# Linear attention with relative positions between group and batch normalisation

A Trainium2 kernel in raw Bass, and a series of changes to it. Each change is traced through the code, then its result is given.

The first block of the printed main part scales the weights and splits them into fp16 high and low parts. The second block loops over images with `Fori` and over the entries of `fills`: the tensor engine fills one of five PSUM banks by three-term matmuls, the scalar engine evacuates the high part (for "yh" the square), and the vector engine evacuates the remainder (for "yh" the whole value) and frees the bank. Meanwhile the tensor, scalar, vector and GpSimd engines form the softmax numerator, the context and the sums for the batch normalisation, and the sync queue loads `x` and stores q, y and the context to DRAM scratch. The last block reloads the scratch tensors, forms the output projection, adds the residual from `x_res` and stores the result. Inside the loops, the ordering between engines and DMAs comes from semaphores whose thresholds are counted per image, tile and bank fill.

## The inputs

The reference program's inputs, by name, type and shape:

~~~text
x: float32 [8, 256, 64, 64]
L0_conv_w_qkv: float32 [1536, 256]
L0_conv_w_out: float32 [256, 512]
L0_conv_b_out: float32 [256]
L0_conv_rel_rows: float32 [127, 64]
L0_conv_rel_columns: float32 [127, 64]
L0_conv_bn_gamma: float32 [64]
L0_conv_bn_beta: float32 [64]
~~~

## The kernel

This version passes the check below. Parts that the changes do not touch are left out, as marked.

~~~python
from contextlib import ExitStack
import concourse.bass as bass
from concourse import mybir
F32 = mybir.dt.float32
F16 = mybir.dt.float16
ALU = mybir.AluOpType
ACT = mybir.ActivationFunctionType
AX = mybir.AxisListType
P = 128
GN_EPS = 1e-5
BN_EPS = 1e-5
TINY = 1e-30
BANKS = 5
BANK = 512
YST = 2
YSQ = 2
def attention_kernel(nc, x, w_qkv_t, w_out_t, b_out, rel_rows_t, rel_cols_t, gamma, beta,
                     ident_in, group_in, parity_in, out):
    NB, C, H, W = x.shape
    CC = C // P
    DK = rel_rows_t.shape[0]
    HID = w_out_t.shape[0]
    HP = HID // P
    PIX = H * W
    HALF = W // 2
    NT = NB * HP
    NREL = 2 * W - 1
# ... lines 28 to 30 left out
    N_BN = float(NB * (HID // DK) * PIX)
    q_dram = nc.dram_tensor("q_scratch", (NT, 2, DK, 2, 2, H * HALF), F16, kind="Internal").ap()
    y_dram = nc.dram_tensor("y_scratch", (NT, 2, HALF, 2, H, DK), F32, kind="Internal").ap()
    c_dram = nc.dram_tensor("ctx_scratch", (NT, P, DK), F32, kind="Internal").ap()
    TERMS = ((0, 0), (0, 1), (1, 0))
    KV, Q, SX, YH = 2 * 8, 8, 8, 8
# ... lines 37 to 47 left out
    NF = len(fills)
# ... lines 49 to 51 left out
    with ExitStack() as top:
        def sb(name, shape, dt, c=top):
            return c.enter_context(nc.sbuf_tensor(name, list(shape), dt))
        def ps(name, shape, c=top):
            return c.enter_context(nc.psum_tensor(name, list(shape), F32))
        def sem(name, c=top):
            return c.enter_context(nc.semaphore(name))
# ... lines 59 to 91 left out
            def _(sp):
                sp.dma_start(w_f[:, :, :], w_qkv_t.rearrange("(a p) n -> p a n", p=P)).then_inc(s_ld, 16)
                sp.dma_start(wo_f[:, :, :], w_out_t.rearrange("(a p) n -> p a n", p=P)).then_inc(s_ld, 16)
                sp.dma_start(ident[:, :], ident_in[:, :]).then_inc(s_ld, 16)
                sp.dma_start(group[:, :], group_in[:, :]).then_inc(s_ld, 16)
                sp.dma_start(parity[:, :], parity_in[:, :]).then_inc(s_ld, 16)
                for g in range(2):
                    sp.dma_start(rel_in[g * 64:g * 64 + 64, 0, :], rel_rows_t[:, :]).then_inc(s_ld, 16)
                    sp.dma_start(rel_in[g * 64:g * 64 + 64, 1, :], rel_cols_t[:, :]).then_inc(s_ld, 16)
                sp.wait_ge(s_ld, 144)
            @block.gpsimd
            def _(pool):
                pool.wait_ge(s_mx, 4)
                pool.partition_all_reduce(scale_all[:, :], mx[:, :], P, bass.bass_isa.ReduceOp.max).then_inc(s_all, 1)
                pool.memset(minus_half[:, :], -0.5).then_inc(s_all, 1)
            @block.vector
            def _(dve):
                dve.memset(rr_f[:, :], 0.0).then_inc(s_zero, 1)
                dve.memset(rc_f[:, :], 0.0).then_inc(s_zero, 1)
                dve.memset(ones[:, :], 1.0)
                dve.wait_ge(s_ld, 144)
                dve.wait_ge(s_zero, 2)
                for g in range(2):
                    s = slice(g * 64, g * 64 + 64)
                    dve.tensor_copy(rr_f[s, g:2 * NREL:2], rel_in[s, 0, :]).then_inc(s_zero, 1)
                    dve.tensor_copy(rc_f[s, g:2 * NREL:2], rel_in[s, 1, :]).then_inc(s_zero, 1)
                dve.wait_ge(s_zero, 6)
                for n, t in enumerate((w_f[:, :, :], rr_f[:, :], rc_f[:, :], wo_f[:, :, :])):
                    axis = AX.XY if n in (0, 3) else AX.X
                    dve.tensor_reduce(mx[:, n:n + 1], t, axis, ALU.max,
                                      apply_absolute_value=True).then_inc(s_mx, 1)
                dve.wait_ge(s_all, 1)
                dve.tensor_scalar(scale_all[:, :], scale_all[:, :], TINY, None, ALU.max).then_inc(s_sc, 1)
                dve.wait_ge(s_sc, 1)
                dve.reciprocal(inv_all[:, :], scale_all[:, :]).then_inc(s_sc, 1)
                dve.tensor_tensor(factors[:, 1:2], scale_all[:, 0:1], scale_all[:, 0:1], ALU.mult).then_inc(s_sc, 1)
                dve.tensor_tensor(factors[:, 2:3], scale_all[:, 0:1], scale_all[:, 2:3], ALU.mult).then_inc(s_sc, 1)
                dve.wait_ge(s_sc, 4)
                dve.tensor_tensor(factors[:, 0:1], scale_all[:, 0:1], inv_all[:, 2:3], ALU.mult).then_inc(s_sc, 1)
                dve.tensor_tensor(factors[:, 1:2], factors[:, 1:2], scale_all[:, 1:2], ALU.mult).then_inc(s_sc, 1)
                dve.tensor_tensor(factors[:, 2:3], factors[:, 2:3], scale_all[:, 3:4], ALU.mult).then_inc(s_sc, 1)
                n = 7
                for src, hi, lo, k in ((w_f, w_hi, w_lo, 0), (rr_f, rr_hi, rr_lo, 1), (rc_f, rc_hi, rc_lo, 2)):
                    s, h, l = (t[:, :, :] if k == 0 else t[:, :] for t in (src, hi, lo))
                    dve.tensor_scalar(s, s, inv_all[:, k:k + 1], None, ALU.mult).then_inc(s_sc, 1)
                    dve.wait_ge(s_sc, n + 1)
                    dve.tensor_copy(h, s).then_inc(s_sc, 1)
                    dve.wait_ge(s_sc, n + 2)
                    dve.tensor_tensor(l, s, h, ALU.subtract).then_inc(s_sc, 1)
                    n += 3
                dve.wait_ge(s_sc, n)
        with p1, nc.Block() as block:
# ... lines 144 to 149 left out
            VW = P + 2
# ... lines 151 to 155 left out
            sx_lo = sb("sx_lo", [P, 2 * HALF, 2, H], F16, p1)
            yst = sb("yst", [P, YST, BANK], F32, p1)
            ysq = sb("ysq", [P, YSQ, BANK], F32, p1)
            kmax_halves = sb("kmax_halves", [P, 2, P], F32, p1)
            kmax = sb("kmax", [P, P], F32, p1)
            diag = sb("diag", [P, P], F32, p1)
            negmax = sb("negmax", [P, P], F32, p1)
            colmax = sb("colmax", [P, 1], F32, p1)
            cden = sb("cden", [P, 1], F32, p1)
            cst = sb("cst", [P, DK], F32, p1)
# ... lines 166 to 172 left out
            hi_done = sem("hi_done", p1)
            freed = sem("freed", p1)
            x_in = sem("x_in", p1)
            bn_done = sem("bn_done", p1)
# ... lines 177 to 179 left out
            x_hi_done = sem("x_hi_done", p1)
            x_lo_a = sem("x_lo_a", p1)
            x_lo_b = sem("x_lo_b", p1)
            kmax_done = sem("kmax_done", p1)
            small = sem("small", p1)
# ... lines 185 to 187 left out
            p_hi_done = sem("p_hi_done", p1)
            p_lo_done = sem("p_lo_done", p1)
            ctx_done = sem("ctx_done", p1)
            ctx_out = sem("ctx_out", p1)
            ctx_st = sem("ctx_st", p1)
            q_st = sem("q_st", p1)
            y_st = [sem(f"y_st{s}", p1) for s in range(YST)]
            sums = sem("sums", p1)
            init = sem("init", p1)
            NXC = 4
            XC = PIX // NXC
            NBN = 16 + 1 + 2 + 2 + 1 + 4 + 2
            def evacuated(b, key):
                return b * NF + (BANKS + 1 + pos[key])
            xh_kv = [t[:, :, :].rearrange("p c (k y) -> p c y k", y=HALF) for t in (x_hi, x_lo)]
            xh_q = [t[:, :, :].rearrange("p c (x g y) -> p c g x y", g=2, y=HALF) for t in (x_hi, x_lo)]
            w_kv = [t[:, :, HID:3 * HID].rearrange("p c (t n) -> p c t n", t=2) for t in (w_hi, w_lo)]
            @block.sync
            def _(sp):
                def load_x(index, nth):
                    sp.wait_ge(x_lo_a, nth * NXC)
                    sp.wait_ge(x_lo_b, nth * NXC)
                    for c in range(CC):
                        sp.dma_start(x_f[:, c, :], x_chunks[index, c]).then_inc(x_in, 16)
                load_x(0, 0)
                with sp.Fori(0, NB) as b:
                    load_x((b + 1) % NB, b + 1)
                    for hp in range(HP):
                        t = b * HP + hp
                        sp.wait_ge(freed, evacuated(b, ("q", hp, Q - 1)))
                        for part, src in enumerate((q_hi, q_lo)):
                            for g in range(2):
                                sp.dma_start(q_dram[t].rearrange("h d l g n -> l g d h n")[part, g],
                                             src[g * 64:g * 64 + 64, :, :, :].rearrange("p h x y -> p h (x y)")
                                             ).then_inc(q_st, 16)
                        for i in range(YH):
                            sp.wait_ge(freed, evacuated(b, ("yh", hp, i)))
                            for g in range(2):
                                sp.dma_start(
                                    y_dram[t, g, 4 * i:4 * i + 4].rearrange("y h x e -> x (y h) e"),
                                    yst[g * 64:g * 64 + 64, i % YST, :].rearrange("p (y e) -> p y e", e=DK)
                                    ).then_inc(y_st[i % YST], 16)
                        sp.wait_ge(ctx_out, t * 3 + 3)
                        sp.dma_start(c_dram[t], cst[:, :]).then_inc(ctx_st, 16)
                sp.wait_ge(q_st, 64 * NT)
                sp.wait_ge(ctx_st, 16 * NT)
                for s in range(YST):
                    sp.wait_ge(y_st[s], 32 * NT * YH // YST)
                sp.wait_ge(x_in, 16 * CC * (NB + 1))
            @block.tensor
            def _(pe):
                def pairs(outs, lhs, rhs, first, last, **kw):
                    for n, (a, m) in enumerate(TERMS):
                        mm = pe.matmul(outs, lhs[a], rhs[m], start=first and n == 0,
                                       stop=last and n == 2, **kw)
                    return mm
                def gn_groups(nth):
                    pe.wait_ge(bn_done, nth * NBN + 21)
                    pe.matmul(gn_ps[:, 0:4], group[:, :], mv[:, :, :].rearrange("p c k -> p (c k)"),
                              start=True, stop=True).then_inc(gn_sum, 1)
                gn_groups(0)
                with pe.Fori(0, NB) as b:
                    for n, (kind, hp, i) in enumerate(fills):
                        t = b * HP + hp
                        r = n % BANKS
                        pe.wait_ge(freed, b * NF + (n + 1))
                        if kind == "kv":
                            if hp == 0 and i == 0:
                                pe.wait_ge(x_lo_a, (b + 1) * NXC)
                                pe.wait_ge(x_lo_b, (b + 1) * NXC)
                            for j in range(2):
                                y2 = 2 * i + j
                                for c in range(CC):
# ... lines 261 to 273 left out
                        elif kind == "sx":
                            if i % 2 == 0:
                                pe.wait_ge(freed, evacuated(b, ("q", hp, i + 1)))
                            for j in range(8):
                                xx = 8 * i + j
# ... lines 279 to 281 left out
                        else:
                            if i == 0:
                                pe.wait_ge(freed, evacuated(b, ("sx", hp, SX - 1)))
                            for j in range(4):
                                y2 = 4 * i + j
# ... lines 287 to 289 left out
                                               [s[:, hp % 2, y2, h2 * 64:h2 * 64 + 64] for s in (v_hi, v_lo)],
                                               True, True)
                        mm.then_inc(filled, 1)
                        for h in range(HP):
                            if n == after_kv[h] + 2:
                                pe.wait_ge(kmax_done, (b * HP + h) * 3 + 3)
                                pe.transpose(small_ps[:, 0:P], kmax[:, :], ident[:, :]).then_inc(small, 1)
                            if n == after_kv[h] + 5:
                                pe.wait_ge(max_done, (b * HP + h) * 3 + 2)
                                pe.matmul(small_ps[:, P:2 * P], ones[:, :], diag[:, :],
                                          start=True, stop=True).then_inc(small, 1)
                        if (kind, i) == ("yh", YH - 1):
                            pe.wait_ge(p_lo_done, t * 4 + 4)
                            pe.wait_ge(ctx_out, t * 3)
                            for y2 in range(HALF):
                                for k, (a, m) in enumerate(TERMS):
                                    mm = pe.matmul(ctx_ps[:, 0:VW], (p_hi, p_lo)[a][:, y2, :],
                                                   (v_hi, v_lo)[m][:, hp % 2, y2, :],
                                                   start=(y2 == 0 and k == 0), stop=(y2 == HALF - 1 and k == 2))
                            mm.then_inc(ctx_done, 1)
                        if (kind, hp, i) == ("q", 2, 5):
                            gn_groups(b + 1)
            @block.scalar
            def _(act):
                def split_x(nth, c, piece):
                    act.wait_ge(x_norm, nth * 8 + c * NXC + piece + 1)
                    s = slice(piece * XC, piece * XC + XC)
                    act.activation(x_hi[:, c, s], x_f[:, c, s], ACT.Copy).then_inc(x_hi_done, 1)
                for m in range(8):
                    split_x(0, m // NXC, m % NXC)
                act.wait_ge(init, 4)
                with act.Fori(0, NB) as b:
                    for n, (kind, hp, i) in enumerate(fills):
                        t = b * HP + hp
                        src = bank[:, n % BANKS, :]
                        if kind == "kv" and i == 0:
                            act.wait_ge(p_lo_done, t * 4)
                        if kind == "q" and i == 0:
                            act.wait_ge(q_st, t * 64)
                        if kind == "yh":
                            act.wait_ge(sums, (t * YH + i) * 2 + 4)
                        act.wait_ge(filled, b * NF + (n + 1))
                        if kind == "kv":
                            v = src.rearrange("p (j t n) -> p j t n", j=2, t=2)
                            act.activation(k_f[:, 2 * i:2 * i + 2, :], v[:, :, 0, :], ACT.Copy)
                            act.activation(v_hi[:, hp % 2, 2 * i:2 * i + 2, 0:P], v[:, :, 1, :],
                                           ACT.Copy).then_inc(hi_done, 1)
                        elif kind == "q":
                            x0, h2 = (i // 2) * 16, i % 2
                            act.activation(q_hi[:, h2, x0:x0 + 16, :].rearrange("p x y -> p (x y)"), src,
                                           ACT.Copy).then_inc(hi_done, 1)
                        elif kind == "sx":
                            for g in range(2):
                                o = act.activation(sx_hi[:, :, g, 8 * i:8 * i + 8],
                                                   src.rearrange("p (x h) -> p h x", x=8),
                                                   ACT.Copy, scale=parity[:, g:g + 1])
                            o.then_inc(hi_done, 1)
                        else:
                            act.activation(ysq[:, i % YSQ, :], src, ACT.Square).then_inc(hi_done, 1)
                        for h in range(HP):
                            j = n - after_kv[h] - 8
                            if 0 <= j < 4:
                                c = (b * HP + h) * 4 + (j + 1)
                                act.wait_ge(shifted, c)
                                kk = k_f[:, 8 * j:8 * j + 8, :]
                                act.activation(kk, kk, ACT.Exp, scale=scale_all[:, 0:1]).then_inc(exp_done, 1)
                            j = n - after_kv[h] - 10
                            if 0 <= j < 4:
                                c = (b * HP + h) * 4 + (j + 1)
                                act.wait_ge(exp_done, c)
                                act.wait_ge(ctx_done, b * HP + h)
                                act.activation(p_hi[:, 8 * j:8 * j + 8, :], k_f[:, 8 * j:8 * j + 8, :],
                                               ACT.Copy).then_inc(p_hi_done, 1)
                        if kind in ("sx", "yh") and hp == HP - 1:
                            m = n - pos["sx", HP - 1, 0]
                            if m < 8:
                                split_x(b + 1, m // NXC, m % NXC)
            def context_out(dve, t):
                dve.wait_ge(ctx_done, t + 1)
                dve.wait_ge(ctx_st, t * 16)
                dve.reciprocal(cden[:, :], ctx_ps[:, P:P + 1]).then_inc(ctx_out, 1)
                dve.wait_ge(ctx_out, t * 3 + 1)
                for g in range(2):
                    s = slice(g * 64, g * 64 + 64)
                    dve.tensor_scalar(cst[s, :], ctx_ps[s, g * 64:g * 64 + 64], cden[s, 0:1], factors[s, 0:1],
                                      ALU.mult, ALU.mult).then_inc(ctx_out, 1)
            @block.vector
            def _(dve):
                dve.memset(v_hi[:, 0, :, P:VW], 1.0).then_inc(init, 1)
                dve.memset(v_hi[:, 1, :, P:VW], 1.0).then_inc(init, 1)
                dve.memset(v_lo[:, 0, :, P:VW], 0.0).then_inc(init, 1)
                dve.memset(v_lo[:, 1, :, P:VW], 0.0).then_inc(init, 1)
                dve.memset(colmax[:, :], 0.0).then_inc(freed, BANKS)
                def gn_stats(nth, k):
                    c, j = k // 8, k % 8
                    if k % 8 == 0:
                        dve.wait_ge(x_in, nth * 16 * CC + 16 * CC)
                    dve.bn_stats(bn6[:, c, j, :], x_f[:, c, j * 512:j * 512 + 512]).then_inc(bn_done, 1)
                def gn_channels(nth):
                    base = nth * NBN
                    dve.wait_ge(bn_done, base + 16)
                    dve.memset(spare[:, 0:2], 0.0).then_inc(bn_done, 1)
                    for c in range(CC):
                        dve.bn_aggr(mv[:, c, :], bn6[:, c, :, :].rearrange("p a b -> p (a b)")).then_inc(bn_done, 1)
                    dve.wait_ge(bn_done, base + 19)
                    for c in range(CC):
                        dve.scalar_tensor_tensor(mv[:, c, 1:2], mv[:, c, 0:1], mv[:, c, 0:1], mv[:, c, 1:2],
                                                 ALU.mult, ALU.add).then_inc(bn_done, 1)
                def gn_scale(nth):
                    base = nth * NBN + 21
                    dve.wait_ge(gn_sum, nth + 1)
                    dve.tensor_copy(gs[:, :, :].rearrange("p c k -> p (c k)"), gn_ps[:, 0:4]).then_inc(bn_done, 1)
                    dve.wait_ge(bn_done, base + 1)
# ... lines 403 to 408 left out
                    dve.tensor_scalar(rstd[:, :], rstd[:, :], GN_EPS, None, ALU.add).then_inc(bn_done, 1)
                def gn_bias(nth):
                    base = nth * NBN + 21
                    dve.wait_ge(gn_root, nth + 1)
                    dve.tensor_tensor(nbias[:, :], gs[:, :, 0], rstd[:, :], ALU.mult).then_inc(bn_done, 1)
                    dve.wait_ge(bn_done, base + 6)
                    dve.tensor_scalar(nbias[:, :], nbias[:, :], -1.0, None, ALU.mult).then_inc(bn_done, 1)
                def gn_apply(nth, k):
                    c, j = k // NXC, k % NXC
                    if k == 0:
                        dve.wait_ge(bn_done, nth * NBN + NBN)
                    s = x_f[:, c, j * XC:j * XC + XC]
                    dve.tensor_scalar(s, s, rstd[:, c:c + 1], nbias[:, c:c + 1],
                                      ALU.mult, ALU.add).then_inc(x_norm, 1)
                def split_x(nth, j):
                    dve.wait_ge(x_hi_done, nth * 8 + (j + 1))
                    s = slice(j * XC, j * XC + XC)
                    dve.tensor_tensor(x_lo[:, 0, s], x_f[:, 0, s], x_hi[:, 0, s], ALU.subtract).then_inc(x_lo_a, 1)
                for k in range(16):
                    gn_stats(0, k)
                gn_channels(0)
                gn_scale(0)
                gn_bias(0)
                for k in range(8):
                    gn_apply(0, k)
                for j in range(NXC):
                    split_x(0, j)
                with dve.Fori(0, NB) as b:
                    for n, (kind, hp, i) in enumerate(fills):
                        t = b * HP + hp
                        src = bank[:, n % BANKS, :]
                        if kind == "yh":
                            dve.wait_ge(y_st[i % YST], (t * (YH // YST) + i // YST) * 32)
                            dve.wait_ge(sums, (t * YH + i) * 2 + 4)
                        dve.wait_ge(hi_done, b * NF + (n + 1))
                        if kind == "kv":
                            v = src.rearrange("p (j t n) -> p j t n", j=2, t=2)
                            dve.tensor_tensor(v_lo[:, hp % 2, 2 * i:2 * i + 2, 0:P], v[:, :, 1, :],
                                              v_hi[:, hp % 2, 2 * i:2 * i + 2, 0:P], ALU.subtract).then_inc(freed, 1)
                            if i % 8 == 7:
                                j = i // 8
                                dve.tensor_reduce(kmax_halves[:, j, :],
                                                  k_f[:, 16 * j:16 * j + 16, :].rearrange("p y c -> p c y"),
                                                  AX.X, ALU.max).then_inc(kmax_done, 1)
                            if i == KV - 1:
# ... lines 454 to 460 left out
                        elif kind == "q":
                            x0, h2 = (i // 2) * 16, i % 2
                            dve.tensor_tensor(q_lo[:, h2, x0:x0 + 16, :].rearrange("p x y -> p (x y)"), src,
                                              q_hi[:, h2, x0:x0 + 16, :].rearrange("p x y -> p (x y)"),
                                              ALU.subtract).then_inc(freed, 1)
                            if (hp, i) == (2, 3):
                                gn_channels(b + 1)
                            if (hp, i) == (2, 7):
                                gn_scale(b + 1)
                        elif kind == "sx":
                            if (hp, i) == (2, 4):
                                gn_bias(b + 1)
                            for g in range(2):
                                s = slice(8 * i, 8 * i + 8)
                                o = dve.scalar_tensor_tensor(sx_lo[:, :, g, s],
                                                             src.rearrange("p (x h) -> p h x", x=8),
                                                             parity[:, g:g + 1], sx_hi[:, :, g, s],
                                                             ALU.mult, ALU.subtract)
                            o.then_inc(freed, 1)
                        else:
                            dve.tensor_copy(yst[:, i % YST, :], src).then_inc(freed, 1)
                        for h in range(HP):
                            th = b * HP + h
                            if n == after_kv[h] + 3:
                                dve.wait_ge(small, th * 2 + 1)
                                dve.tensor_reduce(colmax[:, :], small_ps[:, 0:P], AX.X, ALU.max,
                                                  negate=True).then_inc(max_done, 1)
                                dve.wait_ge(max_done, th * 3 + 1)
                                dve.tensor_scalar(diag[:, :], ident[:, :], colmax[:, 0:1], None,
                                                  ALU.mult).then_inc(max_done, 1)
                            if n == after_kv[h] + 6:
# ... lines 492 to 494 left out
                            if 0 <= j < 4:
                                dve.wait_ge(p_hi_done, th * 4 + (j + 1))
                                s = slice(8 * j, 8 * j + 8)
                                dve.tensor_tensor(p_lo[:, s, :], k_f[:, s, :], p_hi[:, s, :],
                                                  ALU.subtract).then_inc(p_lo_done, 1)
                        if (kind, i) == ("q", 4) and hp > 0:
                            context_out(dve, b * HP + (hp - 1))
                        if (kind, hp) in (("sx", HP - 1), ("yh", HP - 1)):
                            m = n - pos["sx", HP - 1, 0] - 1
                            if 0 <= m < NXC:
                                split_x(b + 1, m)
                    context_out(dve, b * HP + (HP - 1))
            @block.gpsimd
            def _(pool):
                def split_x(nth, j):
                    pool.wait_ge(x_hi_done, nth * 8 + (NXC + j + 1))
                    s = slice(j * XC, j * XC + XC)
                    pool.tensor_tensor(x_lo[:, 1, s], x_f[:, 1, s], x_hi[:, 1, s], ALU.subtract).then_inc(x_lo_b, 1)
                def gn_power(nth):
                    pool.wait_ge(bn_done, nth * NBN + 26)
                    pool.tensor_tensor(rstd[:, :], rstd[:, :], minus_half[:, 0:CC], ALU.pow).then_inc(gn_root, 1)
                def shift(t, j):
                    if j == 0:
                        pool.wait_ge(max_done, t * 3 + 3)
                    kk = k_f[:, 8 * j:8 * j + 8, :]
                    pool.tensor_tensor(kk, kk, negmax[:, :].unsqueeze(1).to_broadcast([P, 8, P]),
                                       ALU.add).then_inc(shifted, 1)
                def take_sums(b, hp, i):
                    u = (b * HP + hp) * YH + i
                    pool.wait_ge(freed, evacuated(b, ("yh", hp, i)))
                    pool.wait_ge(sums, u * 2 + 5)
                    pool.tensor_tensor(acc[:, 0, :], acc[:, 0, :], yst[:, i % YST, :], ALU.add).then_inc(sums, 1)
                    pool.wait_ge(sums, u * 2 + 6)
                    pool.tensor_tensor(acc[:, 1, :], acc[:, 1, :], ysq[:, i % YSQ, :], ALU.add).then_inc(sums, 1)
                pool.memset(acc[:, :, :], 0.0).then_inc(sums, 6)
                gn_power(0)
                for j in range(NXC):
                    split_x(0, j)
                with pool.Fori(0, NB) as b:
                    for hp in range(HP):
                        if hp > 0:
                            for i in range(YH - 2):
                                take_sums(b, hp - 1, i)
                        for j in range(4):
                            shift(b * HP + hp, j)
                        if hp > 0:
                            for i in range(YH - 2, YH):
                                take_sums(b, hp - 1, i)
                        if hp == 2:
                            gn_power(b + 1)
                    for j in range(NXC):
                        split_x(b + 1, j)
                    for i in range(YH):
                        take_sums(b, HP - 1, i)
        SY, RO, PR = 8, 8, CC * 8
        fills2 = [("sy", 0, i) for i in range(SY)]
        for hp in range(HP):
            for i in range(RO):
                if hp + 1 < HP:
                    fills2.append(("sy", hp + 1, i))
                fills2.append(("ro", hp, i))
        fills2 += [("pr", 0, i) for i in range(PR)]
        NF2 = len(fills2)
        assert NF2 % BANKS == 0
        pos2 = {f: n for n, f in enumerate(fills2)}
        YC = 4
        XY = H // YC
        XS = 4
        with ExitStack() as p2, nc.Block() as block:
# ... lines 564 to 576 left out
            cb_lo = sb("cb_lo", [P, 2, 2, DK], F16, p2)
            x_res = sb("x_res", [P, XS, BANK], F32, p2)
            bias = sb("bias", [P, CC], F32, p2)
            gam = sb("gam", [P, DK], F32, p2)
# ... lines 581 to 587 left out
            hi_done = sem("hi_done2", p2)
            freed = sem("freed2", p2)
            const_in = sem("const_in", p2)
            stat = sem("stat", p2)
# ... lines 592 to 596 left out
            c_in = sem("c_in", p2)
            x_in = [sem(f"xr_in{s}", p2) for s in range(XS)]
            y_norm = sem("y_norm", p2)
            yb_hi_done = sem("yb_hi_done", p2)
            yb_lo_done = sem("yb_lo_done", p2)
            cb_hi_done = sem("cb_hi_done", p2)
            cb_lo_done = sem("cb_lo_done", p2)
            out_st = [sem(f"out_st{s}", p2) for s in range(XS)]
            NSTAT = 12
            def done2(b, key):
                return b * NF2 + (NF2 + BANKS + 1 + pos2[key])
            @block.sync
            def _(sp):
                sp.dma_start(gam[:, :], gamma.unsqueeze(0).to_broadcast([P, DK])).then_inc(const_in, 16)
                sp.dma_start(bet[:, :], beta.unsqueeze(0).to_broadcast([P, DK])).then_inc(const_in, 16)
                sp.dma_start(bias[:, :], b_out.rearrange("(c p) -> p c", p=P),
                             allow_slow_non_contiguous=True).then_inc(const_in, 16)
                sp.dma_start(wo_f[:, :, :], w_out_t.rearrange("(a p) n -> p a n", p=P)).then_inc(const_in, 16)
                with sp.Fori(0, NB) as b:
                    for hp in range(HP):
                        t = b * HP + hp
                        if hp >= 2:
                            sp.wait_ge(freed, done2(b, ("ro", hp - 2, RO - 1)))
                        else:
                            sp.wait_ge(freed, b * NF2 + (BANKS + 1 + pos2["ro", hp + 2, RO - 1]))
                        sp.dma_start(q2[:, hp % 2, :, :, :, :].rearrange("p l g x y -> p (l g x y)"),
                                     q_dram[t].rearrange("h d l g n -> (h d) (l g n)")).then_inc(q_in[hp % 2], 16)
                        sp.wait_ge(cb_lo_done, t + 1)
                        sp.dma_start(c_f[:, :], c_dram[t]).then_inc(c_in, 16)
                        for c in range(YC):
                            sp.wait_ge(yb_lo_done, t * YC + (c + 1))
                            sp.dma_start(y_f[:, c, :, :].rearrange("p x e -> p (x e)"),
                                         y_dram[t].rearrange("g y h x e -> (g y h) (x e)")
                                         [:, c * XY * DK:(c + 1) * XY * DK]).then_inc(y_in[c], 16)
                    for u in range(PR):
                        m, nn = u % CC, u // CC
                        sp.wait_ge(out_st[u % XS], (b * (PR // XS) + u // XS) * 16)
                        sp.dma_start(x_res[:, u % XS, :], x_chunks[b, m][:, nn * BANK:(nn + 1) * BANK]
                                     ).then_inc(x_in[u % XS], 16)
                for s in range(XS):
                    sp.wait_ge(out_st[s], 16 * NB * PR // XS)
            @block.tensor
            def _(pe):
                pe.wait_ge(stat, 1)
                pe.matmul(small_ps[:, 0:2 * DK], ones[:, :], st[:, :, :].rearrange("p s e -> p (s e)"),
                          start=True, stop=True).then_inc(stat_ps, 1)
                pe.wait_ge(stat, NSTAT)
                with pe.Fori(0, NB) as b:
                    for n, (kind, hp, i) in enumerate(fills2):
                        t = b * HP + hp
                        r = n % BANKS
                        pe.wait_ge(freed, b * NF2 + (NF2 + n + 1))
                        if kind == "sy":
                            if i == 0:
                                pe.wait_ge(q_in[hp % 2], (b * 2 + (hp // 2 + 1)) * 16)
                            for j in range(8):
                                y = 8 * i + j
                                for k, (a, m) in enumerate(TERMS):
                                    mm = pe.matmul(bank[:, r, j * 64:j * 64 + 64],
                                                   (rc_hi, rc_lo)[a][:, 2 * (W - 1 - y):2 * (W - 1 - y) + P],
                                                   q2[:, hp % 2, m, y // HALF, :, y % HALF],
                                                   start=k == 0, stop=k == 2)
                        elif kind == "ro":
                            if i == 0:
                                pe.wait_ge(cb_lo_done, t + 2)
                                pe.wait_ge(freed, done2(b, ("sy", hp, SY - 1)))
                            if i % 2 == 0:
                                pe.wait_ge(yb_lo_done, t * YC + (YC + i // 2 + 1))
                            for k, (a, m) in enumerate(TERMS):
                                pe.matmul(bank[:, r, :], (cb_hi, cb_lo)[a][:, hp % 2, :, :].rearrange("p g e -> p (g e)"),
                                          q2[:, hp % 2, m, :, 8 * i:8 * i + 8, :].rearrange("p g x y -> p x g y"),
                                          start=k == 0, stop=False, skip_group_check=True)
                            for j in range(8):
                                xx = 8 * i + j
                                for k, (a, m) in enumerate(TERMS):
                                    mm = pe.matmul(bank[:, r, j * 64:j * 64 + 64],
                                                   (yb_hi, yb_lo)[a][:, xx, :, :].rearrange("p g e -> p (g e)"),
                                                   (sy_hi, sy_lo)[m][:, hp % 2, xx, :],
                                                   start=False, stop=(j == 7 and k == 2), skip_group_check=True)
                        else:
                            if i == 0:
                                pe.wait_ge(freed, done2(b, ("ro", HP - 1, RO - 1)))
                            m, nn = i % CC, i // CC
                            for h in range(HP):
                                for k, (a, mo) in enumerate(TERMS):
                                    mm = pe.matmul(bank[:, r, :], (wo_hi, wo_lo)[a][:, h, m * P:m * P + P],
                                                   (o_hi, o_lo)[mo][:, h, nn * BANK:(nn + 1) * BANK],
                                                   start=(h == 0 and k == 0), stop=(h == HP - 1 and k == 2))
                        mm.then_inc(filled, 1)
            @block.scalar
            def _(act):
                def split_context(t, hp):
                    act.wait_ge(c_in, t * 16 + 16)
                    for g in range(2):
                        s = slice(g * 64, g * 64 + 64)
                        o = act.activation(cb_hi[s, hp % 2, g, :], c_f[s, :], ACT.Copy)
                    o.then_inc(cb_hi_done, 1)
                def split_piece(t, c):
                    act.wait_ge(y_norm, t * (2 * YC) + (2 * c + 2))
                    for g in range(2):
                        o = act.activation(yb_hi[:, c * XY:(c + 1) * XY, g, :], y_f[:, c, :, :], ACT.Copy,
                                           scale=parity[:, g:g + 1])
                    o.then_inc(yb_hi_done, 1)
                def store(b, u):
                    m, nn = u % CC, u // CC
                    act.wait_ge(freed, done2(b, ("pr", 0, u)))
                    act.dma_start(out_chunks[b, m][:, nn * BANK:(nn + 1) * BANK],
                                  x_res[:, u % XS, :]).then_inc(out_st[u % XS], 16)
                act.wait_ge(const_in, 64)
                act.wait_ge(init, 4)
                with act.Fori(0, NB) as b:
                    split_context(b * HP, 0)
                    for n, (kind, hp, i) in enumerate(fills2):
                        t = b * HP + hp
                        if kind == "pr":
                            act.wait_ge(x_in[i % XS], (b * (PR // XS) + (i // XS + 1)) * 16)
                            act.activation(x_res[:, i % XS, :], x_res[:, i % XS, :], ACT.Identity,
                                           bias=bias[:, i % CC:i % CC + 1]).then_inc(hi_done, 1)
                            if i > 0:
                                store(b, i - 1)
                            continue
                        act.wait_ge(filled, b * NF2 + (n + 1))
                        src = bank[:, n % BANKS, :]
                        if kind == "sy":
                            act.activation(sy_hi[:, hp % 2, :, 8 * i:8 * i + 8],
                                           src.rearrange("p (y x) -> p x y", y=8), ACT.Copy).then_inc(hi_done, 1)
                            if hp == 0 and i % 2 == 1:
                                split_piece(t, i // 2)
                        else:
                            act.activation(o_hi[:, hp, i * BANK:(i + 1) * BANK], src, ACT.Copy).then_inc(hi_done, 1)
                            if hp + 1 < HP:
                                if i == 0:
                                    split_context(t + 1, hp + 1)
                                if i % 2 == 1:
                                    split_piece(t + 1, i // 2)
                    store(b, PR - 1)
            @block.vector
            def _(dve):
# ... lines 735 to 781 left out
                with dve.Fori(0, NB) as b:
                    split_context(b * HP, 0)
                    for n, (kind, hp, i) in enumerate(fills2):
# ... lines 785 to 787 left out
                        if kind == "sy":
                            s = slice(8 * i, 8 * i + 8)
                            dve.tensor_tensor(sy_lo[:, hp % 2, :, s], src.rearrange("p (y x) -> p x y", y=8),
                                              sy_hi[:, hp % 2, :, s], ALU.subtract).then_inc(freed, 1)
                            if hp == 0 and i % 2 == 1:
                                split_piece(t, i // 2)
                        elif kind == "ro":
                            s = slice(i * BANK, (i + 1) * BANK)
                            dve.tensor_tensor(o_lo[:, hp, s], src, o_hi[:, hp, s], ALU.subtract).then_inc(freed, 1)
                            if hp + 1 < HP:
                                if i == 0:
# ... lines 799 to 801 left out
                        else:
                            dve.wait_ge(filled, b * NF2 + (n + 1))
                            dve.scalar_tensor_tensor(x_res[:, i % XS, :], src, factors[:, 2:3],
                                                     x_res[:, i % XS, :], ALU.mult, ALU.add).then_inc(freed, 1)
            @block.gpsimd
            def _(pool):
                pool.wait_ge(stat, 7)
                pool.tensor_tensor(var[:, :], var[:, :], minus_half[:, :], ALU.pow).then_inc(root, 1)
                pool.wait_ge(stat, 11)
                with pool.Fori(0, NT) as t:
                    for c in range(YC):
                        yy = y_f[:, c, :, :]
                        pool.wait_ge(y_in[c], t * 16 + 16)
                        pool.tensor_tensor(yy, yy, y_mul[:, :].unsqueeze(1).to_broadcast([P, XY, DK]),
                                           ALU.mult).then_inc(y_norm, 1)
                        pool.wait_ge(y_norm, t * (2 * YC) + (2 * c + 1))
                        pool.tensor_tensor(yy, yy, y_add[:, :].unsqueeze(1).to_broadcast([P, XY, DK]),
                                           ALU.add).then_inc(y_norm, 1)
def kernel(x, L0_conv_w_qkv, L0_conv_w_out, L0_conv_b_out, L0_conv_rel_rows, L0_conv_rel_columns,
# ... lines 821 to 838 left out
    args = [nc.dram_tensor(n, a.shape, mybir.dt.from_np(a.dtype), kind="ExternalInput").ap()
            for n, a in arrays.items()]
    out = nc.dram_tensor("out", arrays["x"].shape, F32, kind="ExternalOutput").ap()
# ... lines 842 to 845 left out
~~~

## The check

Each version is built for the chip and then run in the instruction-level simulator with its race detector on. The run must end, and the outputs must be finite and agree with the reference within bounds. A version can fail by a data race (a PSUM bank conflict among them), a semaphore race, a deadlock, NaN or inf, wrong values, a read of memory that it has not written, or a refusal by the build. The simulator fills memory that was never written with NaN and refuses most reads of bytes that still belong to an earlier tile.

## Change 1, to the kernel above

This one passes the check and is taken as given; some later changes start from it.

~~~diff
--- before.py
+++ after.py
@@ -204,12 +204,18 @@
             w_kv = [t[:, :, HID:3 * HID].rearrange("p c (t n) -> p c t n", t=2) for t in (w_hi, w_lo)]
             @block.sync
             def _(sp):
+                first = 0
                 def load_x(index, nth):
-                    sp.wait_ge(x_lo_a, nth * NXC)
-                    sp.wait_ge(x_lo_b, nth * NXC)
+                    if nth is not first:
+                        sp.wait_ge(x_lo_a, nth * NXC)
+                        sp.wait_ge(x_lo_b, nth * NXC)
                     for c in range(CC):
                         sp.dma_start(x_f[:, c, :], x_chunks[index, c]).then_inc(x_in, 16)
-                load_x(0, 0)
+                sp.sem_inc(q_st, 64)
+                sp.sem_inc(ctx_st, 16)
+                for s in range(YST):
+                    sp.sem_inc(y_st[s], 32)
+                load_x(0, first)
                 with sp.Fori(0, NB) as b:
                     load_x((b + 1) % NB, b + 1)
                     for hp in range(HP):
@@ -227,12 +233,12 @@
                                     y_dram[t, g, 4 * i:4 * i + 4].rearrange("y h x e -> x (y h) e"),
                                     yst[g * 64:g * 64 + 64, i % YST, :].rearrange("p (y e) -> p y e", e=DK)
                                     ).then_inc(y_st[i % YST], 16)
-                        sp.wait_ge(ctx_out, t * 3 + 3)
+                        sp.wait_ge(ctx_out, t * 3 + 4)
                         sp.dma_start(c_dram[t], cst[:, :]).then_inc(ctx_st, 16)
-                sp.wait_ge(q_st, 64 * NT)
-                sp.wait_ge(ctx_st, 16 * NT)
+                sp.wait_ge(q_st, 64 * (NT + 1))
+                sp.wait_ge(ctx_st, 16 * (NT + 1))
                 for s in range(YST):
-                    sp.wait_ge(y_st[s], 32 * NT * YH // YST)
+                    sp.wait_ge(y_st[s], 32 * (NT * YH // YST + 1))
                 sp.wait_ge(x_in, 16 * CC * (NB + 1))
             @block.tensor
             def _(pe):
@@ -245,6 +251,7 @@
                     pe.wait_ge(bn_done, nth * NBN + 21)
                     pe.matmul(gn_ps[:, 0:4], group[:, :], mv[:, :, :].rearrange("p c k -> p (c k)"),
                               start=True, stop=True).then_inc(gn_sum, 1)
+                pe.sem_inc(ctx_done, 1)
                 gn_groups(0)
                 with pe.Fori(0, NB) as b:
                     for n, (kind, hp, i) in enumerate(fills):
@@ -299,8 +306,8 @@
                                 pe.matmul(small_ps[:, P:2 * P], ones[:, :], diag[:, :],
                                           start=True, stop=True).then_inc(small, 1)
                         if (kind, i) == ("yh", YH - 1):
-                            pe.wait_ge(p_lo_done, t * 4 + 4)
-                            pe.wait_ge(ctx_out, t * 3)
+                            pe.wait_ge(p_lo_done, t * 4 + 5)
+                            pe.wait_ge(ctx_out, t * 3 + 1)
                             for y2 in range(HALF):
                                 for k, (a, m) in enumerate(TERMS):
                                     mm = pe.matmul(ctx_ps[:, 0:VW], (p_hi, p_lo)[a][:, y2, :],
@@ -365,10 +372,10 @@
                             if m < 8:
                                 split_x(b + 1, m // NXC, m % NXC)
             def context_out(dve, t):
-                dve.wait_ge(ctx_done, t + 1)
-                dve.wait_ge(ctx_st, t * 16)
+                dve.wait_ge(ctx_done, t + 2)
+                dve.wait_ge(ctx_st, t * 16 + 16)
                 dve.reciprocal(cden[:, :], ctx_ps[:, P:P + 1]).then_inc(ctx_out, 1)
-                dve.wait_ge(ctx_out, t * 3 + 1)
+                dve.wait_ge(ctx_out, t * 3 + 2)
                 for g in range(2):
                     s = slice(g * 64, g * 64 + 64)
                     dve.tensor_scalar(cst[s, :], ctx_ps[s, g * 64:g * 64 + 64], cden[s, 0:1], factors[s, 0:1],
@@ -379,7 +386,9 @@
                 dve.memset(v_hi[:, 1, :, P:VW], 1.0).then_inc(init, 1)
                 dve.memset(v_lo[:, 0, :, P:VW], 0.0).then_inc(init, 1)
                 dve.memset(v_lo[:, 1, :, P:VW], 0.0).then_inc(init, 1)
-                dve.memset(colmax[:, :], 0.0).then_inc(freed, BANKS)
+                dve.sem_inc(freed, BANKS)
+                dve.sem_inc(ctx_out, 1)
+                dve.sem_inc(p_lo_done, 1)
                 def gn_stats(nth, k):
                     c, j = k // 8, k % 8
                     if k % 8 == 0:
@@ -438,7 +447,7 @@
                         t = b * HP + hp
                         src = bank[:, n % BANKS, :]
                         if kind == "yh":
-                            dve.wait_ge(y_st[i % YST], (t * (YH // YST) + i // YST) * 32)
+                            dve.wait_ge(y_st[i % YST], (t * (YH // YST) + (i // YST + 1)) * 32)
                             dve.wait_ge(sums, (t * YH + i) * 2 + 4)
                         dve.wait_ge(hi_done, b * NF + (n + 1))
                         if kind == "kv":
@@ -612,6 +621,8 @@
                 sp.dma_start(bias[:, :], b_out.rearrange("(c p) -> p c", p=P),
                              allow_slow_non_contiguous=True).then_inc(const_in, 16)
                 sp.dma_start(wo_f[:, :, :], w_out_t.rearrange("(a p) n -> p a n", p=P)).then_inc(const_in, 16)
+                for s in range(XS):
+                    sp.sem_inc(out_st[s], 16)
                 with sp.Fori(0, NB) as b:
                     for hp in range(HP):
                         t = b * HP + hp
@@ -630,11 +641,11 @@
                                          [:, c * XY * DK:(c + 1) * XY * DK]).then_inc(y_in[c], 16)
                     for u in range(PR):
                         m, nn = u % CC, u // CC
-                        sp.wait_ge(out_st[u % XS], (b * (PR // XS) + u // XS) * 16)
+                        sp.wait_ge(out_st[u % XS], (b * (PR // XS) + (u // XS + 1)) * 16)
                         sp.dma_start(x_res[:, u % XS, :], x_chunks[b, m][:, nn * BANK:(nn + 1) * BANK]
                                      ).then_inc(x_in[u % XS], 16)
                 for s in range(XS):
-                    sp.wait_ge(out_st[s], 16 * NB * PR // XS)
+                    sp.wait_ge(out_st[s], 16 * (NB * PR // XS + 1))
             @block.tensor
             def _(pe):
                 pe.wait_ge(stat, 1)
~~~

## Change 2, on top of change 1

~~~diff
--- before.py
+++ after.py
@@ -204,20 +204,18 @@
             w_kv = [t[:, :, HID:3 * HID].rearrange("p c (t n) -> p c t n", t=2) for t in (w_hi, w_lo)]
             @block.sync
             def _(sp):
-                first = 0
-                def load_x(index, nth):
-                    if nth is not first:
-                        sp.wait_ge(x_lo_a, nth * NXC)
-                        sp.wait_ge(x_lo_b, nth * NXC)
+                def load_x(index):
                     for c in range(CC):
                         sp.dma_start(x_f[:, c, :], x_chunks[index, c]).then_inc(x_in, 16)
                 sp.sem_inc(q_st, 64)
                 sp.sem_inc(ctx_st, 16)
                 for s in range(YST):
                     sp.sem_inc(y_st[s], 32)
-                load_x(0, first)
+                load_x(0)
                 with sp.Fori(0, NB) as b:
-                    load_x((b + 1) % NB, b + 1)
+                    sp.wait_ge(x_lo_a, (b + 1) * NXC)
+                    sp.wait_ge(x_lo_b, (b + 1) * NXC)
+                    load_x((b + 1) % NB)
                     for hp in range(HP):
                         t = b * HP + hp
                         sp.wait_ge(freed, evacuated(b, ("q", hp, Q - 1)))
@@ -330,9 +328,9 @@
                         t = b * HP + hp
                         src = bank[:, n % BANKS, :]
                         if kind == "kv" and i == 0:
-                            act.wait_ge(p_lo_done, t * 4)
+                            act.wait_ge(p_lo_done, t * 4 + 1)
                         if kind == "q" and i == 0:
-                            act.wait_ge(q_st, t * 64)
+                            act.wait_ge(q_st, t * 64 + 64)
                         if kind == "yh":
                             act.wait_ge(sums, (t * YH + i) * 2 + 4)
                         act.wait_ge(filled, b * NF + (n + 1))
@@ -364,7 +362,7 @@
                             if 0 <= j < 4:
                                 c = (b * HP + h) * 4 + (j + 1)
                                 act.wait_ge(exp_done, c)
-                                act.wait_ge(ctx_done, b * HP + h)
+                                act.wait_ge(ctx_done, b * HP + (h + 1))
                                 act.activation(p_hi[:, 8 * j:8 * j + 8, :], k_f[:, 8 * j:8 * j + 8, :],
                                                ACT.Copy).then_inc(p_hi_done, 1)
                         if kind in ("sx", "yh") and hp == HP - 1:
~~~

The change moves the `x_lo_a` and `x_lo_b` waits out of `load_x` into the loop, and raises the scalar engine's thresholds on `p_lo_done`, `q_st` and `ctx_done` by one seed. Two things are to be checked: whether those three thresholds are reachable in the first pass and name the previous tile's work afterwards, and whether each reload of `x_f` follows all three `split_x` readers.

Each of the three semaphores has a seed issued ahead of its engine's loop: `dve.sem_inc(p_lo_done, 1)`, `sp.sem_inc(q_st, 64)` and `pe.sem_inc(ctx_done, 1)`. For tile 0 the new thresholds are 1, 64 and 1, which the seeds alone meet. A tile adds four to `p_lo_done`, 2 × 2 × 16 = 64 to `q_st` and one to `ctx_done`. So `t * 4 + 1`, `t * 64 + 64` and `b * HP + (h + 1)` require all subtractions, q stores and context matmuls of tiles 0 to t − 1. The unseeded kernel names the same events with `t * 4`, `t * 64` and `b * HP + h`, so no new edge can close a circle.

After the normalisation in place, which the copies await through `x_norm`, `x_f` is read by the scalar copies into `x_hi`, then by the vector and GpSimd subtractions, which wait for those copies through `x_hi_done`. Both subtracting engines split image 0 before their loops and image b + 1 in pass b, `NXC` = 4 pieces each time. In pass b sync waits for `(b + 1) * NXC` on both counts ahead of every load, so image b is fully read. `load_x(0)` replaces nothing that this block has read.

Verdict: it passes the check.

Result: the version passed the check.

## Change 3, to the kernel above

~~~diff
--- before.py
+++ after.py
@@ -204,12 +204,18 @@
             w_kv = [t[:, :, HID:3 * HID].rearrange("p c (t n) -> p c t n", t=2) for t in (w_hi, w_lo)]
             @block.sync
             def _(sp):
+                first = 0
                 def load_x(index, nth):
-                    sp.wait_ge(x_lo_a, nth * NXC)
-                    sp.wait_ge(x_lo_b, nth * NXC)
+                    if nth is not first:
+                        sp.wait_ge(x_lo_a, nth * NXC)
+                        sp.wait_ge(x_lo_b, nth * NXC)
                     for c in range(CC):
                         sp.dma_start(x_f[:, c, :], x_chunks[index, c]).then_inc(x_in, 16)
-                load_x(0, 0)
+                sp.sem_inc(q_st, 64)
+                sp.sem_inc(ctx_st, 16)
+                for s in range(YST):
+                    sp.sem_inc(y_st[s], 32)
+                load_x(0, first)
                 with sp.Fori(0, NB) as b:
                     load_x((b + 1) % NB, b + 1)
                     for hp in range(HP):
~~~

The change adds `sem_inc` seeds to `q_st`, `ctx_st` and each `y_st` on the sync queue, and makes `load_x` skip its waits when `nth` is `first`. Two things are to be checked: whether `q_hi`, `q_lo`, `cst` and `yst` are rewritten only after the stores reading them complete, and whether every `load_x` inside `Fori` waits on `x_lo_a` and `x_lo_b`.

`q_st`, `ctx_st` and each `y_st` now start at 64, 16 and 32, while the readers keep `t * 64`, `t * 16` and `(t * (YH // YST) + i // YST) * 32`. For tile 1 the first two thresholds are 64 and 16, so the seeds meet them and neither wait names tile 0's stores any more.

`yst` is rewritten sooner, inside tile 0. After "yh" 0 sync issues two stores from slot 0, one per half of the partitions, which would take `y_st[0]` from 32 to 48 and 64. At i = 2 vector returns to slot 0 and waits for 32, which the seed already supplies. Its wait on `sums` for 8 covers GpSimd's reads of the slot, and `hi_done` the scalar engine; neither waits for these stores. `dve.tensor_copy(yst[:, i % YST, :], src)` can therefore overwrite bytes that a store is still reading. Sync's closing waits lag by the same seeds, but they come after the last tile.

Inside `Fori` the argument is `b + 1`, a different object from `first`, so both waits are issued there. The skipped waits had threshold zero. The fault is the race on `yst`.

Verdict: it fails with a data race.

Result: the version failed with a data race.

~~~text
RaceCondition: Single-core race (core 0)
WRITE(yst) without proper synchronization with prior op READ(yst) that updates y_st0 to 48, but this WRITE only waited on y_st0 >= 32. The prior op is SDMA packets on HWDGE queue of SP (qSPDynamicHW) engines 0,1,2,3,4,5,6,7,8,9,10,11,12,13,14,15 (#17 on engine 0).
Prior Instruction I-189 :  SP DMACopy out=[dt.float32@y_scratch_set:R[SP_tmp_187][[64, 64], [4096, 8], [1, 64]], R64[SP_bcreg1_lo:SP_bcreg1_hi]] in=[dt.float32@yst_set:[[1024, 64], [64, 8], [1, 64]], R64[SP_bcreg1_lo:SP_bcreg1_hi]] queue=qSPDynamicHW mode=Copy oob_is_err=True cce_op=AluOpType.bypass single_packet=False ant_dge_precooked=False  update:S[y_st0]+=16
[cut]
~~~

## Change 4, on top of change 1

~~~diff
--- before.py
+++ after.py
@@ -330,9 +330,9 @@
                         t = b * HP + hp
                         src = bank[:, n % BANKS, :]
                         if kind == "kv" and i == 0:
-                            act.wait_ge(p_lo_done, t * 4)
+                            act.wait_ge(p_lo_done, t * 4 + 1)
                         if kind == "q" and i == 0:
-                            act.wait_ge(q_st, t * 64)
+                            act.wait_ge(q_st, t * 64 + 64)
                         if kind == "yh":
                             act.wait_ge(sums, (t * YH + i) * 2 + 4)
                         act.wait_ge(filled, b * NF + (n + 1))
@@ -364,7 +364,7 @@
                             if 0 <= j < 4:
                                 c = (b * HP + h) * 4 + (j + 1)
                                 act.wait_ge(exp_done, c)
-                                act.wait_ge(ctx_done, b * HP + h)
+                                act.wait_ge(ctx_done, b * HP + (h + 1))
                                 act.activation(p_hi[:, 8 * j:8 * j + 8, :], k_f[:, 8 * j:8 * j + 8, :],
                                                ACT.Copy).then_inc(p_hi_done, 1)
                         if kind in ("sx", "yh") and hp == HP - 1:
@@ -641,11 +641,11 @@
                                          [:, c * XY * DK:(c + 1) * XY * DK]).then_inc(y_in[c], 16)
                     for u in range(PR):
                         m, nn = u % CC, u // CC
-                        sp.wait_ge(out_st[u % XS], (b * (PR // XS) + (u // XS + 1)) * 16)
+                        sp.wait_ge(out_st[u % XS], (b * (PR // XS) + u // XS) * 16)
                         sp.dma_start(x_res[:, u % XS, :], x_chunks[b, m][:, nn * BANK:(nn + 1) * BANK]
                                      ).then_inc(x_in[u % XS], 16)
                 for s in range(XS):
-                    sp.wait_ge(out_st[s], 16 * (NB * PR // XS + 1))
+                    sp.wait_ge(out_st[s], 16 * NB * PR // XS)
             @block.tensor
             def _(pe):
                 pe.wait_ge(stat, 1)
~~~

The change raises the scalar engine's thresholds on `p_lo_done`, `q_st` and `ctx_done` by one seed, and lowers the last block's thresholds on the seeded `out_st` by 16. Two things are to be checked: whether the scalar engine's new `ctx_done` threshold can be met before it writes `p_hi`, and whether each load into an `x_res` slot waits until the previous store from that slot has completed.

`ctx_done` starts at 1 from `pe.sem_inc(ctx_done, 1)` and gains one per tile. `b * HP + (h + 1)` is 1 for tile 0, met by the seed, and later asks for the context matmuls of tiles 0 to t − 1, the events that the unseeded kernel names with `b * HP + h`. `t * 4 + 1` and `t * 64 + 64` likewise add exactly the seeds of `p_lo_done` and `q_st`. The scalar engine's waits can be met.

Each `out_st` starts at 16, and sync now waits for `(b * (PR // XS) + u // XS) * 16`. In pass 0 that is 0 for u = 0 to 3 and 16 for u = 4. The seed supplies 16, so sync can issue the u = 4 load into slot 0 before any store, or even the u = 0 load, has finished.

Both loads write `x_res[:, 0, :]`, and no wait on `x_in[0]` stands between them on sync. The Trainium skill's page "DMA: Bandwidth & Descriptors" says that sharing a queue or engine does not order two DMAs' writes. The two writes race. The final `out_st` waits also miss the last store per slot, but only after the loop.

Verdict: it fails with a data race.

Result: the version failed with a data race.

~~~text
RaceCondition: Single-core race (core 0)
WRITE(x_res) without proper synchronization with prior op WRITE(x_res) that updates xr_in0 to 16, but this WRITE only waited on xr_in0 >= 0. Both are SDMA packets (numbered per (queue, engine) ring, over the whole run, in the order their producers registered them): prior is packets on HWDGE queue of SP (qSPDynamicHW) engines 0,1,2,3,4,5,6,7,8,9,10,11,12,13,14,15 (#727 on engine 0); current is packets on HWDGE queue of SP (qSPDynamicHW) engines 0,1,2,3,4,5,6,7,8,9,10,11,12,13,14,15 (#731 on engine 0): same ring (engine 0), but no packet from #727 up to (not including) #731 carries DMB or WB, an [cut]
[cut]
~~~
